# A change to a kernel

A Trainium2 kernel in raw Bass. Each change is traced through the code before it is run; then its result is given, and at the end why.

## The inputs

From the reference program:

~~~python
kernel_name = 'mk_macaron_d1_jaxref_r8_9120e1'
_drawn_inputs = setup_inputs
def setup_inputs(seed: int=0):
    np.random.seed(seed)
    _w = jnp.asarray
    def _L0_attn_setup():
        import jax, jax.numpy as jnp
        import numpy as np
        import math
        NUM_HEADS = 16
        ROPE_BASE = 10000.0
        def _rope_cos_sin(seq_len, head_dim, dtype):
            half = head_dim // 2
            inv_freq = 1.0 / ROPE_BASE ** (jnp.arange(0, head_dim, 2, dtype=jnp.float32) / head_dim)
            t = jnp.arange(seq_len, dtype=jnp.float32)
            freqs = jnp.einsum('i,j->ij', t, inv_freq)
            cos = jnp.cos(freqs).astype(dtype)[None, None]
            sin = jnp.sin(freqs).astype(dtype)[None, None]
            return (cos, sin)
        def _apply_rope(x, cos, sin):
            half = x.shape[-1] // 2
            x1, x2 = (x[..., :half], x[..., half:])
            return jnp.concatenate([x1 * cos - x2 * sin, x2 * cos + x1 * sin], axis=-1)
        key = jax.random.key(seed)
        ks = jax.random.split(key, 5)
        B, S, H = (2, 256, 256)
        scale = 1.0 / math.sqrt(H)
        return {'hidden_states': jax.random.normal(ks[0], (B, S, H), dtype=jnp.float32), 'Wq': jax.random.normal(ks[1], (H, H), dtype=jnp.float32) * scale, 'Wk': jax.random.normal(ks[2], (H, H), dtype=jnp.float32) * scale, 'Wv': jax.random.normal(ks[3], (H, H), dtype=jnp.float32) * scale, 'Wo': jax.random.normal(ks[4], (H, H), dtype=jnp.float32) * scale}
    _L0_attn_in = _L0_attn_setup()
    def _L0_ffn_setup():
        import jax, jax.numpy as jnp
        import numpy as np
        B, S, D = (2, 128, 256)
        E, F, TOP_K = (8, 176, 2)
        key = jax.random.key(seed)
        k1, k2, k3, k4, k5 = jax.random.split(key, 5)
        scale = 0.02
        return {'hidden_states': jax.random.normal(k1, (B, S, D), jnp.float32), 'gate_w': jax.random.normal(k2, (E, D), jnp.float32) * scale, 'w_gate': jax.random.normal(k3, (E, D, F), jnp.float32) * scale, 'w_up': jax.random.normal(k4, (E, D, F), jnp.float32) * scale, 'w_down': jax.random.normal(k5, (E, F, D), jnp.float32) * scale}
    _L0_ffn_in = _L0_ffn_setup()
    _d = {'L0_attn_hidden_states': _L0_attn_in['hidden_states'], 'L0_attn_Wq': _L0_attn_in['Wq'], 'L0_attn_Wk': _L0_attn_in['Wk'], 'L0_attn_Wv': _L0_attn_in['Wv'], 'L0_attn_Wo': _L0_attn_in['Wo'], 'L0_ffn_gate_w': _L0_ffn_in['gate_w'], 'L0_ffn_w_gate': _L0_ffn_in['w_gate'], 'L0_ffn_w_up': _L0_ffn_in['w_up'], 'L0_ffn_w_down': _L0_ffn_in['w_down']}
    _x0 = _d['L0_attn_hidden_states']
    _d['L0_attn_hidden_states'] = jax.random.normal(jax.random.fold_in(jax.random.key(seed), 1), (4, 1024, 256), dtype=_x0.dtype)
    del _x0
    return _d
def setup_inputs(seed=0):
    import zlib
    import numpy as np
    out = dict(_drawn_inputs(seed))
    spreads = {}
    factors = {'L0_ffn_gate_w': 6.682,
     'L0_ffn_w_gate': 5.861,
     'L0_ffn_w_up': 5.803,
     'L0_ffn_w_down': 5.792}
    for name, (base, spread) in spreads.items():
        noise = np.random.default_rng([zlib.crc32(name.encode()), seed]).standard_normal(out[name].shape)
        drawn = base * np.exp(spread * noise) if base else spread * noise
        out[name] = jnp.asarray(drawn.astype(out[name].dtype))
    for name, factor in factors.items():
        out[name] = (out[name] * factor).astype(out[name].dtype)
    return out
~~~

## The kernel

This version passes the check below. Parts that the changes do not touch are left out, as marked.

~~~python
from contextlib import ExitStack
import numpy as np
import concourse.bass as bass
from concourse import mybir
from concourse.alu_op_type import AluOpType as ALU
F32 = mybir.dt.float32
F32R = mybir.dt.float32r
BF16 = mybir.dt.bfloat16
I32 = mybir.dt.int32
U32 = mybir.dt.uint32
ACT = mybir.ActivationFunctionType
AX = mybir.AxisListType
P = 128
B, S, D = 4, 1024, 256
T = B * S
NT = T // P
TB = S // P
KD = D // P
E, F, TOPK = 8, 176, 2
FH = F // 2
SLOT_TILES = TOPK * NT + E - 1
DEEP = 8
EPS = 1e-5
NH, HD = 16, 16
HG = 4
NG = NH // HG
HALF = 512
NEG = -3.0e38
EMPTY = 1.0e6
CONST_WIDTHS = [("ident", 128), ("before", 128), ("mask", 512), ("cos", NT * HD), ("sin", NT * HD),
                ("below", E), ("count", 128), ("pair1", TOPK * NT)]
CONST_AT = {}
for _name, _w in CONST_WIDTHS:
    CONST_AT[_name] = (sum(w for _, w in CONST_WIDTHS[:len(CONST_AT)]), _w)
CONST_N = sum(w for _, w in CONST_WIDTHS)
def constants():
    c = np.zeros((P, CONST_N), np.float32)
    def put(name, value):
        at, w = CONST_AT[name]
# ... lines 40 to 57 left out
    def __init__(self, eng, sem):
        self.eng, self.sem, self.n = eng, sem, 0
# ... lines 60 to 62 left out
    def wait(self):
        self.eng.wait_ge(self.sem, self.n)
# ... lines 65 to 68 left out
    def __init__(self, dve, sem, stats, mv, x_sb, variance, mean):
        self.dve, self.sem, self.stats, self.mv, self.x_sb, self.variance, self.mean = dve, sem, stats, mv, x_sb, variance, mean
    def tile(self, t, u):
        self.dve.bn_stats(self.stats[:, u, :], self.x_sb[:, t, :]).then_inc(self.sem, 1)
# ... lines 73 to 75 left out
        at = 4 * (i % 2)
# ... lines 77 to 95 left out
class Semaphores:
    def __init__(self, nc):
        self.nc, self.taken = nc, []
    def __enter__(self):
        return self
    def new(self, name):
        self.taken.append(self.nc.alloc_semaphore(name=name))
        return self.taken[-1]
# ... lines 104 to 106 left out
def ffn_phase(nc, tag, cst, x_sb, rstd, nmr, w_mix, gate_sb, w_gate, w_up, w_down, xn_dram, y_dram, spare, out):
    ctx = ExitStack()
    with Semaphores(nc) as sems, ctx:
        def sb(name, shape, dt=F32):
            return ctx.enter_context(nc.sbuf_tensor(f"{tag}_{name}", shape, dt))
        def pb(name, shape, dt=F32):
            return ctx.enter_context(nc.psum_tensor(f"{tag}_{name}", shape, dt))
        def sem(name):
            return sems.new(f"{tag}_{name}")
        carved = [0]
        def carve(rows, *shape):
            n = int(np.prod(shape))
            at, carved[0] = carved[0], carved[0] + n
            assert carved[0] <= T // P * D
            names = "abcd"[:len(shape)]
            return spare[0:rows, at:at + n].rearrange(f"p ({' '.join(names)}) -> p {' '.join(names)}", **dict(zip(names, shape)))
        gu_hi = sb("gu_hi", [P, E, KD, 2 * F], F32R)
# ... lines 124 to 151 left out
        EIGHTS = SLOT_TILES // 8 + 2
# ... lines 153 to 211 left out
        def gu_src(w, e):
            return w[e, :, :].rearrange("(k p) f -> p k f", p=P)
# ... lines 214 to 216 left out
        def is_tile(j):
            return not isinstance(j, int) or 0 <= j < SLOT_TILES
        def is_token_tile(t):
            return not isinstance(t, int) or 0 <= t < NT
        @block.sync
        def _(sp):
            def load_weights(e):
                if e >= 2:
                    sp.wait_ge(w_parts, 2 * (e - 1))
                sp.dma_start(gu_raw[:, e % 2, :, 0:F], gu_src(w_gate, e)).then_inc(gu_in[e % 2], 16)
                sp.dma_start(gu_raw[:, e % 2, :, F:2 * F], gu_src(w_up, e)).then_inc(gu_in[e % 2], 16)
                sp.dma_start(dn_raw[:, e % 2, :, :], w_down[e, :, :].rearrange("(c p) d -> p c d", p=FH)).then_inc(dn_in[e % 2], 16)
            load_weights(0)
            load_weights(1)
            for t in range(NT):
                sp.wait_ge(xn_ready, t + 1)
                sp.dma_start(xn_dram[t * P:(t + 1) * P, :], xn[:, t % 8, :]).then_inc(xn_stored[t % 8], 16)
                if t % 5 == 4 and t // 5 + 2 < E:
                    load_weights(t // 5 + 2)
            for q in range(DEEP):
                sp.wait_ge(scattered[q], 16 * len(range(q, SLOT_TILES, DEEP)))
            if out is not None:
                for t in range(NT):
                    sp.wait_ge(mixed, t - 7 + 8)
                    sp.dma_start(yb[:, t % 8, :, :].rearrange("p c d -> p (c d)"),
                                 y_dram[t * P * TOPK:(t + 1) * P * TOPK, :].rearrange("(p c) d -> p (c d)", c=TOPK)
                                 ).then_inc(y_in[t % 8], 16)
                for q in range(4):
                    sp.wait_ge(mixed, 8 + 8 * (q + 1))
                    sp.dma_start(out[q * 8 * P:(q + 1) * 8 * P, :].rearrange("(t p) d -> p t d", p=P),
                                 x_sb[:, 8 * q:8 * q + 8, :]).then_inc(out_stored, 16)
                sp.wait_ge(out_stored, 64)
        @block.gpsimd
        def _(pool):
            own = Own(pool, w_own)
            norm_factors(pool, own, minus_half, rstd, nmr, moments)
            for e in range(E):
                pool.wait_ge(gu_in[e % 2], 32 * (e // 2 + 1))
                own.then_wait(pool.tensor_copy(gu_hi[:, e, :, :], gu_raw[:, e % 2, :, :]))
                pool.tensor_tensor(gu_lo[:, e, :, :], gu_raw[:, e % 2, :, :], gu_hi[:, e, :, :].bitcast(F32),
                                   ALU.subtract).then_inc(w_parts, 1)
                pool.wait_ge(dn_in[e % 2], 16 * (e // 2 + 1))
                own.then_wait(pool.tensor_copy(dn_hi[:, e, :, :], dn_raw[:, e % 2, :, :]))
                pool.tensor_tensor(dn_lo[:, e, :, :], dn_raw[:, e % 2, :, :], dn_hi[:, e, :, :].bitcast(F32),
                                   ALU.subtract).then_inc(w_parts, 1)
            for u in range(8):
                pool.wait_ge(xn_stored[u], 16 * (NT // 8))
            pool.wait_ge(xn_turned, NT)
            pool.memset(xg, 0.0).then_inc(pool_init, 1)
            pool.wait_ge(pool_init, 1)
            pool.wait_ge(slots_ready, 1)
            last_token, last_pair = pool.to_reg(T - 1), pool.to_reg(TOPK * T - 1)
            def gather(slot, token):
                pool.indirect_dma_start(xg[:, slot, :], None, xn_dram, bass.IndirectOffsetOnAxis(ap=token, axis=0),
                                        bounds_check=last_token, oob_is_err=False).then_inc(gathered[slot], 16)
            def scatter(j, slot, pair):
                pool.wait_ge(y_out, j + 1)
                pool.indirect_dma_start(y_dram, bass.IndirectOffsetOnAxis(ap=pair, axis=0), y_sb[:, slot, :], None,
                                        bounds_check=last_pair, oob_is_err=False).then_inc(scattered[slot], 16)
            def step(j, u, token, pair):
                if token is not None:
                    wait(pool, xT_ready, j + 2)
                    gather((j + DEEP + 1) % DEEP, token)
                if pair is not None:
                    scatter(j - 2, (j - 2) % DEEP, pair)
            def fixed_step(j):
                step(j, j % 4, token_i[:, j + DEEP + 1:j + DEEP + 2] if is_tile(j + DEEP + 1) else None, pair_i[:, j - 2:j - 1] if is_tile(j - 2) else None)
            for j in range(-DEEP - 1, SLOT_TILES + 2):
                fixed_step(j)
# ... lines 286 to 297 left out
            own.inc(dve.tensor_copy(before_bf[:], cst("before")))
# ... lines 299 to 301 left out
            def over_experts(x):
                return x.unsqueeze(2).to_broadcast(by_tile)
# ... lines 304 to 526 left out
def known(n, *values):
    return isinstance(n, int) and n in values
def wait(eng, semaphore, value):
    if not isinstance(value, int) or value > 0:
        eng.wait_ge(semaphore, value)
YB = 4
RTS = 3
AHEAD = 8
UNITS1 = [(h, i, k0, n) for h in range(HG) for i in range(TB)
          for k0, n in ([(0, P * (i + 1))] if i < TB // 2 else [(0, HALF), (HALF, P * (i + 1) - HALF)])]
UNITS2 = [(half, j, max(HALF * half, P * j), HALF * (half + 1) - max(HALF * half, P * j), pair)
          for half in range(2) for j in range(4 * half + 4) for pair in range(2)]
N1, N2, NV = len(UNITS1), len(UNITS2), len(UNITS2) // 2
CUTS = [n for n, (half, j, _, _, _) in enumerate(UNITS2) if j >= 4 * half]
LAG = 3
TERMS = [(0, 0), (0, 1), (0, 2), (1, 0), (1, 1), (2, 0)]
RUNS = [(0, 3), (3, 2), (5, 1)]
MAX_ROW = len(TERMS) * HD
ROWS = MAX_ROW + 2
RING = 4
def first_pass_schedule():
    times = [nq + (V_SHARE * UNITS2[s - LAG][3] if s % 2 and s >= LAG else 0) for s, (_, _, _, nq, _) in enumerate(UNITS2)]
    done, total, all_keys = sum(times[:MAX_STEP]), sum(times), sum(n for _, _, _, n in UNITS1)
    at = all_keys * (1 - done / total)
    r, keys, ahead, steps = 0, 0, 1, []
    while keys < at:
        keys += UNITS1[r][3]
        r += 1
    early = r
    for time in times:
        at += time * all_keys / total
        units = []
        while keys < at - 1e-6 and (ahead == 1 or r < early):
            units.append((ahead, r))
            keys += UNITS1[r][3]
            r += 1
            if r == N1:
                r, ahead = 0, 2
        steps.append(units)
    while r < early:
        steps[-1].append((2, r))
        r += 1
    return steps, early
SPLIT = 2
V_SHARE = 1.0
MAX_STEP = 16
STEPS, EARLY = first_pass_schedule()
assert sum(len(u) for u in STEPS) == N1
MAX_STEP = [s for s, u in enumerate(STEPS) if (1, N1 - 1) in u][0]
PASSED = [[("scores", ahead, r) for ahead, r in units] for units in STEPS]
PASSED[LAG + 2].append(("sums", -1, 1))
PASSED[12].append(("sums", 0, 0))
PASSED[MAX_STEP + 2].append(("maxima", 1, 0))
PER_GROUP = sum(len(x) for x in PASSED)
assert PER_GROUP % 3 == 0 and MAX_STEP + 4 < N2
class Stacks:
    def __init__(self, ctx, nc, sems, qk_dram):
        def sb(name, shape):
            return ctx.enter_context(nc.sbuf_tensor(f"st_{name}", shape, BF16))
        self.qk_dram = qk_dram
        self.q = [sb(f"q{i}", [ROWS, HG, S]) for i in range(RING)]
        self.k = [sb(f"k{i}", [ROWS, HG, S]) for i in range(RING)]
        self.filled = sems.new("st_filled")
        self.loaded = [sems.new(f"st_loaded{i}") for i in range(RING)]
        self.stored = [sems.new(f"st_stored{u}") for u in range(RTS)]
        self.rT_hi, self.rT_mid, self.rT_lo = (
            ctx.enter_context(nc.sbuf_tensor(f"st_rT_{part}", [P, RTS, 2 * KD, 2 * P], BF16)) for part in ("hi", "mid", "lo"))
    def fill(self, dve):
        for k in self.k:
            dve.memset(k[MAX_ROW:ROWS, :, :].rearrange("p h s -> p (h s)"), 1.0).then_inc(self.filled, 1)
    def row(self, stack, part):
        return stack[MAX_ROW + part:MAX_ROW + part + 1, :, :].rearrange("o h (i s) -> o (h i) s", s=P)
    def wait_stored(self, sp, batch):
        for u in range(RTS):
            sp.wait_ge(self.stored[u], 48 * len(range(u, TB // 2 * (batch + 1), RTS)))
    def load(self, sp, g, b, which=range(6)):
        issue = 0
        for qk, stack in ((0, self.q[b]), (1, self.k[b])):
            parts = self.qk_dram.rearrange("z b c (f r) s -> z (b c f) r s", f=2)[:, bass.ds((g // NG) * 2 * NG + g % NG + qk * NG, 1), :, :]
            parts = parts.rearrange("z o (j h) s -> (z o) j (h s)", j=HD)
            for first, n in RUNS:
                part = TERMS[first][qk]
                src = parts[part:part + 1].to_broadcast([n, HD, HG * S]) if qk == 0 else parts[part:part + n]
                issue += 1
                if issue - 1 in which:
                    sp.dma_start(stack[HD * first:HD * (first + n), :, :].rearrange("p h s -> p (h s)"), src).then_inc(self.loaded[b], 16)
def projection_phase(nc, cst, x_sb, rstd, nmr, w_mix, y_dram, v_sb, qkv_hi, qkv_lo, qk_dram, stacks):
    ctx = ExitStack()
    with Semaphores(nc) as sems, ctx:
        def sb(name, shape, dt=F32):
            return ctx.enter_context(nc.sbuf_tensor(f"p_{name}", shape, dt))
        def pb(name, shape, dt=F32):
            return ctx.enter_context(nc.psum_tensor(f"p_{name}", shape, dt))
        def sem(name):
            return sems.new(f"p_{name}")
        QK = 2 * D
        minus_half = sb("minus_half", [P, 4])
        yb = sb("yb", [P, YB, TOPK, D])
        stats, mv = sb("stats", [P, 8, 6]), sb("mv", [P, 8, 2])
        xn = sb("xn", [P, 2, D])
        xT_hi = sb("xT_hi", [P, 2, KD, P], F32R)
        xT_lo = sb("xT_lo", [P, 2, KD, P], F32R)
        by_cos = sb("by_cos", [P, 2, QK])
        by_sin = sb("by_sin", [P, 2, QK])
        roped = sb("roped", [P, 2, QK])
        rT_hi, rT_mid, rT_lo = stacks.rT_hi, stacks.rT_mid, stacks.rT_lo
        rT_rest = sb("rT_rest", [P, 2, 2 * KD, P])
        ps_xT = [pb(f"ps_xT{i}", [P, KD, P]) for i in range(2)]
        ps_qk = [pb(f"ps_qk{i}", [P, QK]) for i in range(2)]
        ps_v = [pb(f"ps_v{i}", [P, D]) for i in range(2)]
        ps_rT = [pb(f"ps_rT{i}", [P, 2 * KD, P]) for i in range(2)]
        pool_own, moments = sem("pool_own"), sem("moments")
        xn_ready, xT_ready, xhi_ready, xlo_ready = sem("xn_ready"), sem("xT_ready"), sem("xhi_ready"), sem("xlo_ready")
        qkv_ready, v_out, angled, roped_ready = sem("qkv_ready"), sem("v_out"), sem("angled"), sem("roped_ready")
        rT_ready, rhi_ready, rest_ready, rmid_ready, rlo_ready = (
            sem("rT_ready"), sem("rhi_ready"), sem("rest_ready"), sem("rmid_ready"), sem("rlo_ready"))
        stored = stacks.stored
        y_in = [sem(f"y_in{i}") for i in range(YB)]
        weighted, begun, mixed, stats_own, var_ready = sem("weighted"), sem("begun"), sem("mixed"), sem("stats_own"), sem("var_ready")
        block = ctx.enter_context(nc.Block())
        def tiles(eng, step):
            for t in range(-AHEAD - 1, NT + 3):
                step(t, t % 8)
        def is_tile(t):
            return not isinstance(t, int) or 0 <= t < NT
        def beside(rT, u):
            return rT[:, u // 2 % RTS, :, P * (u % 2):P * (u % 2) + P]
        @block.sync
        def _(sp):
            def load_y(t):
                wait(sp, mixed, t - YB + 1)
                sp.dma_start(yb[:, t % YB, :, :].rearrange("p c d -> p (c d)"),
                             y_dram[t * P * TOPK:(t + 1) * P * TOPK, :].rearrange("(p c) d -> p (c d)", c=TOPK)).then_inc(y_in[t % YB], 16)
            def store(pair):
                b, u = pair // (TB // 2), pair % (TB // 2)
                sp.wait_ge(rlo_ready, 2 * pair + 2)
                for part, rT in enumerate((rT_hi, rT_mid, rT_lo)):
                    to = qk_dram[part, b, :, :, 2 * P * u:2 * P * (u + 1)]
                    sp.dma_start(to.rearrange("c r s -> r c s"), rT[:, pair % RTS, :, :]).then_inc(stored[pair % RTS], 16)
            def load_stacks(n):
                g, part = n // (2 * len(RUNS)), n % (2 * len(RUNS))
                if n == 0:
                    stacks.wait_stored(sp, 0)
                stacks.load(sp, g, g, range(part, part + 1))
            def step(t, u):
                if is_tile(t + AHEAD + 3):
                    load_y(t + AHEAD + 3)
                if t >= 5 and t % 2 == 1:
                    store((t - 5) // 2)
                if t >= 14 and t % 2 == 0:
                    load_stacks((t - 14) // 2)
            for t in range(2):
                load_y(t)
            tiles(sp, step)
            store(NT // 2 - 1)
            load_stacks(4 * len(RUNS) - 1)
        @block.gpsimd
        def _(pool):
            own = Own(pool, pool_own)
            own.then_wait(pool.memset(minus_half[:], -0.5))
            def mix_first(t):
                pool.wait_ge(weighted, t + 1)
                pool.tensor_tensor(x_sb[:, t, :], yb[:, t % YB, 0, :], x_sb[:, t, :], ALU.add).then_inc(begun, 1)
            def norm_factors_of(i):
                four = slice(4 * i, 4 * i + 4)
                pool.wait_ge(var_ready, i + 1)
                own.then_wait(pool.tensor_tensor(rstd[:, four], rstd[:, four], minus_half[:], ALU.pow))
                pool.tensor_tensor(nmr[:, four], nmr[:, four], rstd[:, four], ALU.mult).then_inc(moments, 1)
            def r_low(t, u):
                pool.wait_ge(rmid_ready, t + 1)
                pool.tensor_tensor(beside(rT_lo, u), rT_rest[:, u % 2, :, :], beside(rT_mid, u), ALU.subtract).then_inc(rlo_ready, 1)
            def add(t, b):
                pool.wait_ge(angled, t + 1)
                wait(pool, rT_ready, t - 1)
                pool.tensor_tensor(roped[:, b, :].rearrange("p (a j h) -> p a h j", j=HD, h=HG),
                                   by_cos[:, b, :].rearrange("p (a h j) -> p a h j", j=HD, h=HG),
                                   by_sin[:, b, :].rearrange("p (a h j) -> p a h j", j=HD, h=HG), ALU.add).then_inc(roped_ready, 1)
            def step(t, u):
                if t % 4 == 1 and is_tile(t + 3):
                    norm_factors_of((t + 3) // 4)
                if is_tile(t + AHEAD + 1):
                    mix_first(t + AHEAD + 1)
                if is_tile(t):
                    add(t, u % 2)
                if is_tile(t - 3):
                    r_low(t - 3, t - 3)
            tiles(pool, step)
        @block.vector
        def _(dve):
            def x_low(t, b):
                dve.wait_ge(xhi_ready, t + 1)
                wait(dve, qkv_ready, t - 1)
                dve.tensor_tensor(xT_lo[:, b, :, :], ps_xT[b][:], xT_hi[:, b, :, :].bitcast(F32), ALU.subtract).then_inc(xlo_ready, 1)
            def turn_angles(t, b):
                dve.wait_ge(qkv_ready, t + 1)
                wait(dve, roped_ready, t - 1)
                halves = [P, 2 * NH, HD]
                cos = cst("cos").rearrange("p (t d) -> p t d", d=HD)[:, bass.ds(t, 1), :].to_broadcast(halves)
                sin = cst("sin").rearrange("p (t d) -> p t d", d=HD)[:, bass.ds(t, 1), :].to_broadcast(halves)
                x = ps_qk[b][:].rearrange("p (h d) -> p h d", d=HD)
                dve.tensor_tensor(by_cos[:, b, :].rearrange("p (h d) -> p h d", d=HD), x, cos, ALU.mult)
                y = by_sin[:, b, :].rearrange("p (h d) -> p h d", d=HD)
                dve.tensor_tensor(y[:, :, 0:HD // 2], x[:, :, HD // 2:HD], sin[:, :, 0:HD // 2], ALU.mult)
                dve.tensor_tensor(y[:, :, HD // 2:HD], x[:, :, 0:HD // 2], sin[:, :, HD // 2:HD], ALU.mult).then_inc(angled, 1)
            def rest(t, u):
                dve.wait_ge(rhi_ready, t + 1)
                wait(dve, rlo_ready, t - 1)
                dve.tensor_tensor(rT_rest[:, u % 2, :, :], ps_rT[u % 2][:], beside(rT_hi, u), ALU.subtract).then_inc(rest_ready, 1)
            stacks.fill(dve)
            moments_of = Moments(dve, stats_own, stats, mv, x_sb, rstd, nmr)
            def mix_second(t):
                dve.wait_ge(begun, t + 1)
                dve.scalar_tensor_tensor(x_sb[:, t, :], yb[:, t % YB, 1, :], w_mix[:, 1, t:t + 1], x_sb[:, t, :],
                                         ALU.mult, ALU.add).then_inc(mixed, 1)
            def step(t, u):
                if t >= 0 and is_tile(t + 1):
                    x_low(t + 1, (u + 1) % 2)
                if is_tile(t):
                    turn_angles(t, u % 2)
                if is_tile(t + AHEAD):
                    mix_second(t + AHEAD)
                if is_tile(t - 2):
                    rest(t - 2, t - 2)
                if is_tile(t + AHEAD - 1):
                    dve.wait_ge(mixed, t + AHEAD)
                    moments_of.tile(t + AHEAD - 1, (t + AHEAD - 1) % 8)
                    if (t + AHEAD) % 4 == 0:
                        moments_of.four((t + AHEAD) // 4 - 1, var_ready)
                if t == -1:
                    x_low(0, 0)
            tiles(dve, step)
        @block.scalar
        def _(act):
            def weigh(t):
                act.wait_ge(y_in[t % YB], 16 * (t // YB + 1))
                first = yb[:, t % YB, 0, :]
                act.activation(first, first, ACT.Copy, scale=w_mix[:, 0, t:t + 1]).then_inc(weighted, 1)
            def normalise(t, b):
                act.wait_ge(moments, t // 4 + 1)
                wait(act, xT_ready, t - 1)
                act.activation(xn[:, b, :], x_sb[:, t, :], ACT.Identity, bias=nmr[:, bass.ds(t, 1)], scale=rstd[:, bass.ds(t, 1)]).then_inc(xn_ready, 1)
            def x_high(t, b):
                act.wait_ge(xT_ready, t + 1)
                wait(act, qkv_ready, t - 1)
                act.activation(xT_hi[:, b, :, :], ps_xT[b][:], ACT.Copy).then_inc(xhi_ready, 1)
            def v_copy(t, b):
                act.wait_ge(qkv_ready, t + 1)
                act.activation(v_sb[:, bass.ds(t // TB, 1), :, bass.ds(t % TB, 1), :].rearrange("p b g t d -> p (b t) g d"),
                               ps_v[b][:].rearrange("p (a g d) -> p a g d", a=1, g=NG), ACT.Copy).then_inc(v_out, 1)
            def r_high(t, u):
                act.wait_ge(rT_ready, t + 1)
                if t % 2 == 0 and t // 2 >= RTS:
                    act.wait_ge(stored[t // 2 % RTS], 48 * (t // 2 // RTS))
                act.activation(beside(rT_hi, u), ps_rT[u % 2][:], ACT.Copy).then_inc(rhi_ready, 1)
            def r_mid(t, u):
                act.wait_ge(rest_ready, t + 1)
                act.activation(beside(rT_mid, u), rT_rest[:, u % 2, :, :], ACT.Copy).then_inc(rmid_ready, 1)
            def step(t, u):
                b = u % 2
                if is_tile(t + AHEAD + 1):
                    weigh(t + AHEAD + 1)
                if is_tile(t + 2):
                    normalise(t + 2, b)
                if is_tile(t + 1):
                    x_high(t + 1, 1 - b)
                if is_tile(t):
                    v_copy(t, b)
                if is_tile(t - 2):
                    r_high(t - 2, t - 2)
                if is_tile(t - 3):
                    r_mid(t - 3, t - 3)
            tiles(act, step)
        @block.tensor
        def _(pe):
            ident = cst("ident")
            def turn_x(t, b):
                pe.wait_ge(xn_ready, t + 1)
                wait(pe, xlo_ready, t - 1)
                for k in range(KD):
                    mm = pe.transpose(ps_xT[b][:, k, :], xn[:, b, k * P:(k + 1) * P], ident)
                mm.then_inc(xT_ready, 1)
            def project(t, b):
                pe.wait_ge(xlo_ready, t + 1)
                wait(pe, angled, t - 1)
                wait(pe, v_out, t - 1)
                n = 0
                for k in range(KD):
                    for x_part, w_part in ((xT_hi, qkv_hi), (xT_hi, qkv_lo), (xT_lo, qkv_hi)):
                        n += 1
                        pe.matmul(ps_qk[b][:], x_part[:, b, k, :], w_part[:, k, 0:QK], start=(n == 1), stop=(n == 3 * KD))
                        mm = pe.matmul(ps_v[b][:], x_part[:, b, k, :], w_part[:, k, QK:QK + D], start=(n == 1), stop=(n == 3 * KD))
                mm.then_inc(qkv_ready, 1)
            def turn_r(t, b):
                pe.wait_ge(roped_ready, t + 1)
                wait(pe, rest_ready, t - 1)
                for c in range(2 * KD):
                    mm = pe.transpose(ps_rT[b][:, c, :], roped[:, b, c * P:(c + 1) * P], ident)
                mm.then_inc(rT_ready, 1)
            def step(t, u):
                b = u % 2
                if is_tile(t + 1):
                    turn_x(t + 1, 1 - b)
                if is_tile(t):
                    project(t, b)
                if is_tile(t - 2):
                    turn_r(t - 2, b)
            tiles(pe, step)
def attention_phase(nc, cst, v_sb, stacks):
    ctx = ExitStack()
    with Semaphores(nc) as sems, ctx:
        def sb(name, shape, dt=F32):
            return ctx.enter_context(nc.sbuf_tensor(f"a_{name}", shape, dt))
        def pb(name, shape, dt=F32):
            return ctx.enter_context(nc.psum_tensor(f"a_{name}", shape, dt))
        def sem(name):
            return sems.new(f"a_{name}")
        q_st, k_st = stacks.q, stacks.k
        v_st = [sb(f"v_st{i}", [P, TB, HG, 2 * HD]) for i in range(2)]
        probs = sb("probs", [P, 4, 2, HALF])
# ... lines 846 to 854 left out
        padded = sem("padded")
        max_in = [sem(f"max_in{i}") for i in range(RING)]
        v_copied, max_high = sem("v_copied"), sem("max_high")
        stack_in = stacks.loaded
        scored, exp_done, cut_done, pv_done = sem("scored"), sem("exp_done"), sem("cut_done"), sem("pv_done")
        passed, taken, max_ready, max_row_ready = sem("passed"), sem("taken"), sem("max_ready"), sem("max_row_ready")
        ctx_out, ctx_turned, recip_ready = sem("ctx_out"), sem("ctx_turned"), sem("recip_ready")
        block = ctx.enter_context(nc.Block())
        NGR = B * NG
        LOADS = 16 * 2 * len(RUNS)
        def groups(eng, group):
            group(0, 0)
            for i in range(0, NGR // RING - 1):
                for r in range(RING):
                    group(RING * i + r + 1, (r + 1) % RING)
            for g in range(NGR - 3, NGR):
                group(g, g % RING)
        def is_last(g):
            return isinstance(g, int) and g == NGR - 1
        def exists(g):
            return not isinstance(g, int) or 0 <= g < NGR
        def is_first(g):
            return isinstance(g, int) and g == 0
        BEFORE = N1 + 1 + EARLY
        def passed_before(g):
            if isinstance(g, int):
                return BEFORE + sum(exists(p + ahead) for p in range(g) for x in PASSED for _, ahead, _ in x)
            return (g - 1) * PER_GROUP + BEFORE + PER_GROUP - 1
        TOTAL = passed_before(NGR)
        def passed_in(g):
            number = passed_before(g)
            bank = number if isinstance(g, int) else passed_before(1)
            k, steps = 0, []
            for x in PASSED:
                steps.append([])
                for kind, ahead, r in x:
                    if exists(g + ahead):
                        steps[-1].append((kind, ahead, r, number + k, (bank + k) % 3))
                        k += 1
            return steps
        @block.sync
        def _(sp):
            def send_max(g, b):
                sp.wait_ge(max_row_ready, g + 1)
                for part in range(2):
                    sp.dma_start(stacks.row(q_st[b], part), max_row[:, part, :]).then_inc(max_in[b], 16)
            stacks.load(sp, 2, 2)
            send_max(0, 0)
            def group(g, b):
                if not (isinstance(g, int) and g > NGR - RING):
                    wait(sp, scored, N2 * g)
                    stacks.wait_stored(sp, (g + RING - 1) // NG)
                    stacks.load(sp, g + RING - 1, (b + RING - 1) % RING)
                if not is_last(g):
                    send_max(g + 1, (b + 1) % RING)
            groups(sp, group)
        @block.gpsimd
        def _(pool):
            def copy_v(g, b):
                wait(pool, pv_done, NV * (g - 1))
                pool.tensor_copy(v_st[b % 2][:, :, :, 0:HD],
                                 v_sb[:].rearrange("p b g t d -> p (b g) t d")[:, bass.ds(g, 1), :, :]
                                 .rearrange("p o t (h d) -> p (o t) h d", d=HD)).then_inc(v_copied, 1)
            copy_v(0, 0)
            zero = pool.to_reg(0.0)
            def group(g, b):
                for c, n in enumerate(CUTS):
                    pool.wait_ge(exp_done, N2 * g + n + 1)
                    tri = probs[:, n % 4, :, 0:P]
                    pool.affine_select(out=tri, in_=tri, compare_op=ALU.is_ge, fill=zero, base=0, pattern=[[0, 2], [1, P]],
                                       channel_multiplier=-1).then_inc(cut_done, 1)
                    if c == 8 and not is_last(g):
                        copy_v(g + 1, (b + 1) % 2)
            groups(pool, group)
        @block.vector
        def _(dve):
            def read_unit(b, r, n, bank):
                h, i, k0, nk = UNITS1[r]
                dve.wait_ge(passed, n + 1)
                if not known(n, 0, 1, 2):
                    dve.wait_ge(taken, n - 2)
                ps = ps_m[bank][:, 0:nk]
                at = max_a[:, b % 2, h, i:i + 1] if k0 == 0 else max_b[:, b % 2, h, i - 4:i - 3]
                if k0 + nk == P * (i + 1):
                    dve.tensor_tensor_reduce(unused[:, bank, 0:nk], ps, cst("mask")[:, HALF - nk:HALF], 1.0, NEG, ALU.add, ALU.max, at).then_inc(taken, 1)
                else:
                    dve.tensor_reduce(at, ps, AX.X, ALU.max).then_inc(taken, 1)
                if r == N1 - 1:
                    dve.wait_ge(taken, n + 1)
                    late = max_a[:, b % 2, :, TB // 2:TB]
                    dve.tensor_tensor(late, late, max_b[:, b % 2, :, :], ALU.max).then_inc(max_ready, 1)
            def rows_of_max(g, n, bank):
                dve.wait_ge(passed, n + 1)
                turned = ps_m[bank][0:HG * TB, 0:P]
                dve.tensor_scalar(max_row[:, 0, :], turned, -1.0, None, ALU.mult).then_inc(max_high, 1)
                dve.wait_ge(max_high, g + 1)
                dve.scalar_tensor_tensor(max_row[:, 1, :], turned, -1.0, max_row[:, 0, :], ALU.mult, ALU.subtract).then_inc(taken, 1)
                dve.wait_ge(taken, n + 1)
                dve.sem_inc(max_row_ready, 1)
            def divide(g, half, n, bank):
                dve.wait_ge(passed, n + 1)
                sums = ps_m[bank][:].rearrange("p (i h d) -> p i h d", i=4, h=HG)
                dve.wait_ge(taken, n - 1)
                dve.reciprocal(recip[:, half, :, :], sums[:, :, :, HD]).then_inc(recip_ready, 1)
                dve.wait_ge(recip_ready, 2 * g + half + 1)
                to = v_sb[:].rearrange("p b g t d -> p (b g) t d")[:, bass.ds(g, 1), 4 * half:4 * half + 4, :]
                to = to.rearrange("p o t (h d) -> p (o t) h d", d=HD)
                dve.tensor_tensor(to, sums[:, :, :, 0:HD], recip[:, half, :, :].unsqueeze(3).to_broadcast([P, 4, HG, HD]), ALU.mult).then_inc(taken, 1)
            for b in range(2):
                dve.memset(v_st[b][:, :, :, HD:HD + 1], 1.0)
                dve.memset(v_st[b][:, :, :, HD + 1:2 * HD], 0.0).then_inc(padded, 1)
            for r in range(N1):
                read_unit(0, r, r, r % 3)
            rows_of_max(0, N1, N1 % 3)
            for r in range(EARLY):
                read_unit(1, r, N1 + 1 + r, (N1 + 1 + r) % 3)
            def group(g, b):
                for step in passed_in(g):
                    for kind, ahead, r, n, bank in step:
                        if kind == "scores":
                            read_unit((b + ahead) % RING, r, n, bank)
                        elif kind == "sums":
                            divide(g + ahead, r, n, bank)
                        else:
                            rows_of_max(g + ahead, n, bank)
            groups(dve, group)
            divide(NGR - 1, 1, TOTAL, TOTAL % 3)
        @block.scalar
        def _(act):
            def evacuate(g, half, before):
                act.wait_ge(pv_done, NV * g + 4 + 8 * half)
                act.wait_ge(passed, before)
                act.activation(ctxT[:, half, :], ps_ctx[:], ACT.Copy).then_inc(ctx_out, 1)
            def group(g, b):
                for s, (half, j, q0, nq, pair) in enumerate(UNITS2):
                    if s == 2 and not is_first(g):
                        evacuate(g - 1, 1, passed_before(g))
                    if s == 10:
                        evacuate(g, 0, passed_before(g))
                    act.wait_ge(scored, N2 * g + s + 1)
                    if not (is_first(g) and s < 4):
                        act.wait_ge(pv_done, NV * g + s // 2 - 1)
                    act.activation(probs[:, s % 4, :, 0:nq], ps_s[s % 2][:, :, 0:nq], ACT.Exp, scale=float(HD) ** -0.5).then_inc(exp_done, 1)
            groups(act, group)
            evacuate(NGR - 1, 1, TOTAL)
        @block.tensor
        def _(pe):
            ident = cst("ident")
            def free(n):
                if not known(n, 0, 1, 2):
                    pe.wait_ge(taken, n - 2)
            def first_unit(b, r, n, bank):
                h, i, k0, nk = UNITS1[r]
                free(n)
                pe.matmul(ps_m[bank][:, 0:nk], q_st[b][0:MAX_ROW, h, P * i:P * i + P], k_st[b][0:MAX_ROW, h, k0:k0 + nk],
                          start=True, stop=True).then_inc(passed, 1)
            def turn_max(g, b, n, bank):
                free(n)
                pe.wait_ge(max_ready, g + 1)
                pe.transpose(ps_m[bank][0:HG * TB, 0:P], max_a[:, b % 2, :, :].rearrange("p h i -> p (h i)"), ident).then_inc(passed, 1)
            def second_unit(g, b, s):
                half, j, q0, nq, pair = UNITS2[s]
                if not (is_first(g) and s < 2):
                    pe.wait_ge(exp_done, N2 * g + s - 1)
                for n in range(2):
                    h = 2 * pair + n
                    mm = pe.matmul(ps_s[s % 2][:, n, 0:nq], k_st[b][:, h, P * j:P * j + P], q_st[b][:, h, q0:q0 + nq],
                                   start=True, stop=True)
                mm.then_inc(scored, 1)
            def times_v(g, b, v):
                half, j, q0, nq, _ = UNITS2[2 * v]
                pe.wait_ge(exp_done, N2 * g + 2 * v + 2)
                if 2 * v in CUTS:
                    pe.wait_ge(cut_done, len(CUTS) * g + CUTS.index(2 * v) + 2)
                if j == 0:
                    wait(pe, ctx_out, 2 * g + half)
                for h in range(HG):
                    mm = pe.matmul(ps_ctx[32 * h:32 * h + 32, q0 - HALF * half:HALF], v_st[b % 2][:, j, h, :],
                                   probs[:, (2 * v + h // 2) % 4, h % 2, 0:nq], start=(j == 0), stop=(j == 4 * half + 3),
                                   skip_group_check=True)
                mm.then_inc(pv_done, 1)
            def turn_ctx(g, half, n, bank):
                free(n)
                pe.wait_ge(ctx_out, 2 * g + half + 1)
                for i in range(4):
                    mm = pe.transpose(ps_m[bank][:, P * i:P * i + P], ctxT[:, half, P * i:P * i + P], ident)
                mm.then_inc(passed, 1)
            pe.wait_ge(stacks.filled, RING)
            pe.wait_ge(stack_in[0], LOADS)
            for r in range(N1):
                first_unit(0, r, r, r % 3)
            turn_max(0, 0, N1, N1 % 3)
            pe.wait_ge(padded, 2)
            pe.wait_ge(stack_in[1], LOADS)
            for r in range(EARLY):
                first_unit(1, r, N1 + 1 + r, (N1 + 1 + r) % 3)
            def group(g, b):
                def pass_on(step):
                    for kind, ahead, r, n, bank in step:
                        to = (b + ahead) % RING
                        if kind == "scores":
                            if r == 0:
                                pe.wait_ge(stack_in[to], turns(g + ahead, to) * LOADS)
                            first_unit(to, r, n, bank)
                        elif kind == "sums":
                            turn_ctx(g + ahead, r, n, bank)
                        else:
                            turn_max(g + ahead, to, n, bank)
                for s, step in enumerate(passed_in(g)):
                    if s == 0:
                        pe.wait_ge(max_in[b], turns(g, b) * 32)
                    second_unit(g, b, s)
                    if s == 1 and not is_first(g):
                        times_v(g - 1, (b - 1) % RING, NV - 1)
                    pass_on(step[:SPLIT])
                    if s % 2 == 1 and s >= LAG:
                        if s == LAG:
                            pe.wait_ge(v_copied, g + 1)
                        times_v(g, b, (s - LAG) // 2)
                    pass_on(step[SPLIT:])
            def turns(g, b):
                if isinstance(g, int):
                    return g // RING + 1
                return (g - b) // RING + 1
            groups(pe, group)
            times_v(NGR - 1, (NGR - 1) % RING, NV - 1)
            turn_ctx(NGR - 1, 1, TOTAL, TOTAL % 3)
def output_phase(nc, cst, x_sb, variance, mean, v_sb, wo_hi, wo_lo, out):
    ctx = ExitStack()
    with Semaphores(nc) as sems, ctx:
        def sb(name, shape, dt=F32):
            return ctx.enter_context(nc.sbuf_tensor(f"o_{name}", shape, dt))
        def pb(name, shape, dt=F32):
            return ctx.enter_context(nc.psum_tensor(f"o_{name}", shape, dt))
        def sem(name):
            return sems.new(f"o_{name}")
        cx = sb("cx", [P, 4, D])
        cT_hi = sb("cT_hi", [P, 4, KD, P], F32R)
        cT_lo = sb("cT_lo", [P, 4, KD, P], F32R)
        stats = sb("stats", [P, 8, 6])
        mv = sb("mv", [P, 8, 2])
        stats_own = sem("stats_own")
        ps_cT = [pb(f"ps_cT{i}", [P, KD, P]) for i in range(4)]
        ps_o = [pb(f"ps_o{i}", [P, D]) for i in range(2)]
        cx_ready, cT_ready, chi_ready, clo_ready, o_ready, summed = (
            sem("cx_ready"), sem("cT_ready"), sem("chi_ready"), sem("clo_ready"), sem("o_ready"), sem("summed"))
        out_stored = sem("out_stored")
        block = ctx.enter_context(nc.Block())
        def tiles(eng, step):
            for t in range(8):
                step(t, t % 4)
            for i in range(2, NT // 4 - 1):
                for u in range(4):
                    step(4 * i + u, u)
            for t in range(NT - 4, NT + 1):
                step(t, t % 4)
        def is_tile(t):
            return not isinstance(t, int) or 0 <= t < NT
        @block.sync
        def _(sp):
            if out is not None:
                sp.wait_ge(summed, NT)
                sp.dma_start(out.rearrange("(t p) d -> p t d", p=P), x_sb[:]).then_inc(out_stored, 16)
                sp.wait_ge(out_stored, 16)
        @block.tensor
        def _(pe):
            def turn(t, b):
                pe.wait_ge(cx_ready, t + 1)
                wait(pe, clo_ready, t - 3)
                for k in range(KD):
                    mm = pe.transpose(ps_cT[b][:, k, :], cx[:, b, k * P:(k + 1) * P], cst("ident"))
                mm.then_inc(cT_ready, 1)
            def product(t, u):
                b = u % 2
                pe.wait_ge(clo_ready, t + 1)
                wait(pe, summed, t - 1)
                n = 0
                for k in range(KD):
                    for c_part, w_part in ((cT_hi, wo_hi), (cT_hi, wo_lo), (cT_lo, wo_hi)):
                        n += 1
                        mm = pe.matmul(ps_o[b][:], c_part[:, u, k, :], w_part[:, k, :], start=(n == 1), stop=(n == 3 * KD))
                mm.then_inc(o_ready, 1)
            def step(t, u):
                if is_tile(t + 2):
                    turn(t + 2, (u + 2) % 4)
                if is_tile(t - 1):
                    product(t - 1, (u - 1) % 4)
            turn(0, 0)
            turn(1, 1)
            tiles(pe, step)
        @block.scalar
        def _(act):
            def fetch(t, b):
                wait(act, cT_ready, t - 3)
                act.activation(cx[:, b, :].rearrange("p (a g d) -> p a g d", a=1, g=NG),
                               v_sb[:, bass.ds(t // TB, 1), :, bass.ds(t % TB, 1), :].rearrange("p b g t d -> p (b t) g d"),
                               ACT.Copy).then_inc(cx_ready, 1)
            def high(t, b):
                act.wait_ge(cT_ready, t + 1)
                wait(act, o_ready, t - 3)
                act.activation(cT_hi[:, b, :, :], ps_cT[b][:], ACT.Copy).then_inc(chi_ready, 1)
            def step(t, u):
                if is_tile(t + 3):
                    fetch(t + 3, (u + 3) % 4)
                if is_tile(t):
                    high(t, u)
            for t in range(3):
                fetch(t, t)
            tiles(act, step)
        @block.vector
        def _(dve):
            def low(t, u):
                dve.wait_ge(chi_ready, t + 1)
                wait(dve, o_ready, t - 3)
                dve.tensor_tensor(cT_lo[:, u, :, :], ps_cT[u][:], cT_hi[:, u, :, :].bitcast(F32), ALU.subtract).then_inc(clo_ready, 1)
            def add(t, b):
                dve.wait_ge(o_ready, t + 1)
                dve.tensor_tensor(x_sb[:, t, :], ps_o[b][:], x_sb[:, t, :], ALU.add).then_inc(summed, 1)
            moments_of = Moments(dve, stats_own, stats, mv, x_sb, variance, mean)
            def step(i, u):
                t = 8 * i + u
                if is_tile(t):
                    low(t, u % 4)
                if is_tile(t - 2):
                    add(t - 2, u % 2)
                if is_tile(t - 3):
                    dve.wait_ge(summed, t - 2)
                    moments_of.tile(t - 3, (u - 3) % 8)
                    if u == 2:
                        moments_of.eight(i - 1)
            for u in range(8):
                step(0, u)
            for i in range(1, NT // 8):
                for u in range(8):
                    step(i, u)
            for u in range(3):
                step(NT // 8, u)
def setup_phase(nc, consts, x, gate_w, wq, wk, wv, wo, const_sb, x_sb, gate_sb, qkv_hi, qkv_lo, wo_hi, wo_lo, variance, mean):
    ctx = ExitStack()
    with ctx:
        raw = ctx.enter_context(nc.sbuf_tensor("s_raw", [P, 4, 2, D], F32))
        gate_raw = ctx.enter_context(nc.sbuf_tensor("s_gate_raw", [E, D], F32))
        ps = [ctx.enter_context(nc.psum_tensor(f"s_ps{i}", [P, 2, 2, P], F32)) for i in range(4)]
        ps_gate = ctx.enter_context(nc.psum_tensor("s_ps_gate", [P, KD, E], F32))
        consts_in = ctx.enter_context(nc.semaphore("s_consts_in"))
        w_in = [ctx.enter_context(nc.semaphore(f"s_w_in{i}")) for i in range(5)]
        stats = ctx.enter_context(nc.sbuf_tensor("s_stats", [P, 8, 6], F32))
        mv = ctx.enter_context(nc.sbuf_tensor("s_mv", [P, 8, 2], F32))
        x_in = [ctx.enter_context(nc.semaphore(f"s_x_in{q}")) for q in range(4)]
        stats_own = ctx.enter_context(nc.semaphore("s_stats_own"))
        turned = ctx.enter_context(nc.semaphore("s_turned"))
        hi_done = ctx.enter_context(nc.semaphore("s_hi_done"))
        lo_done = ctx.enter_context(nc.semaphore("s_lo_done"))
# ... lines 1208 to 1215 left out
        def load_x(eng, q):
            eng.dma_start(x_sb[:, 8 * q:8 * q + 8, :], x[8 * q * P:8 * (q + 1) * P, :].rearrange("(t p) d -> p t d", p=P)).then_inc(x_in[q], 16)
        @block.sync
        def _(sp):
            load_x(sp, 0)
            sp.dma_start(const_sb[:], consts).then_inc(consts_in, 16)
            sp.dma_start(gate_raw[:], gate_w).then_inc(w_in[4], 16)
            for m, w in enumerate((wq, wk, wv, wo)):
                sp.dma_start(raw[:, m, :, :], w.rearrange("(c p) h -> p c h", p=P)).then_inc(w_in[m], 16)
        @block.scalar
        def _(act):
            for q in range(1, 4):
                load_x(act, q)
            for m in range(4):
                act.wait_ge(turned, m + 2)
                act.activation(parts(m)[0].rearrange("p k (c o) -> p k c o", c=2), ps[m][:], ACT.Copy).then_inc(hi_done, 1)
        @block.tensor
        def _(pe):
            pe.wait_ge(consts_in, 16)
            pe.wait_ge(w_in[4], 16)
            for k in range(KD):
                mm = pe.transpose(ps_gate[:, k, :], gate_raw[:, k * P:(k + 1) * P], cst("ident")[0:E, 0:E])
            mm.then_inc(turned, 1)
            for m in range(4):
                pe.wait_ge(w_in[m], 16)
                for k in range(KD):
                    for c in range(2):
                        mm = pe.transpose(ps[m][:, k, c, :], raw[:, m, c, k * P:(k + 1) * P], cst("ident"))
                mm.then_inc(turned, 1)
        @block.vector
        def _(dve):
            moments_of = Moments(dve, stats_own, stats, mv, x_sb, variance, mean)
            for q in range(4):
                dve.wait_ge(x_in[q], 16)
                for u in range(8):
                    moments_of.tile(8 * q + u, u)
                moments_of.eight(q)
            dve.wait_ge(turned, 1)
            dve.tensor_copy(gate_sb[:], ps_gate[:])
            for m in range(4):
                dve.wait_ge(hi_done, m + 1)
                hi, lo = parts(m)
                dve.tensor_tensor(lo.rearrange("p k (c o) -> p k c o", c=2), ps[m][:],
                                  hi.bitcast(F32).rearrange("p k (c o) -> p k c o", c=2), ALU.subtract).then_inc(lo_done, 1)
def program(nc, consts, x, gate_w, w_gate, w_up, w_down, wq, wk, wv, wo, out, phases=("ffn1", "attn", "ffn2")):
    ctx = ExitStack()
    with ctx:
        def sb(name, shape, dt=F32):
            return ctx.enter_context(nc.sbuf_tensor(name, shape, dt))
# ... lines 1265 to 1270 left out
        xn_dram = nc.dram_tensor("xn_dram", [T, D], F32, kind="Internal").ap()
        y_dram = nc.dram_tensor("y_dram", [T * TOPK, D], F32, kind="Internal").ap()
        qk_dram = nc.dram_tensor("qk_dram", [3, B, 2 * KD, P, S], BF16, kind="Internal").ap()
# ... lines 1274 to 1285 left out
        if "attn" in phases:
            with Semaphores(nc) as sems, ExitStack() as stacks_ctx:
                stacks = Stacks(stacks_ctx, nc, sems, qk_dram)
                projection_phase(nc, cst, x_sb, rstd, nmr, w_mix, y_dram, v_sb, qkv_hi, qkv_lo, qk_dram, stacks)
                attention_phase(nc, cst, v_sb, stacks)
            output_phase(nc, cst, x_sb, rstd, nmr, v_sb, wo_hi, wo_lo, out if last == "attn" else None)
        if "ffn2" in phases:
            ffn_phase(nc, "f2", cst, x_sb, rstd, nmr, w_mix, gate_sb, w_gate, w_up, w_down, xn_dram, y_dram, spare, out)
INPUTS = ["L0_attn_hidden_states", "L0_ffn_gate_w", "L0_ffn_w_gate", "L0_ffn_w_up", "L0_ffn_w_down",
          "L0_attn_Wq", "L0_attn_Wk", "L0_attn_Wv", "L0_attn_Wo"]
def kernel(**inputs):
# ... lines 1297 to 1301 left out
    args = [nc.dram_tensor(name, a.shape, mybir.dt.from_np(a.dtype), kind="ExternalInput").ap() for name, a in arrays.items()]
    out = nc.dram_tensor("out", (B, S, D), F32, kind="ExternalOutput").ap()
# ... lines 1304 to 1306 left out
~~~

## The check

Each version is built for the chip and then run in the instruction-level simulator with its race detector on. The run must end, and the outputs must be finite and agree with the reference within bounds. A version can fail by a data race, a semaphore race, a deadlock, NaN or inf, wrong values, a read of memory that it has not written, or a refusal by the build. The simulator fills memory that was never written with NaN and refuses most reads of bytes that still belong to an earlier tile.

## Change 1, to the kernel above

~~~diff
--- before.py
+++ after.py
@@ -591,9 +591,9 @@
         self.stored = [sems.new(f"st_stored{u}") for u in range(RTS)]
         self.rT_hi, self.rT_mid, self.rT_lo = (
             ctx.enter_context(nc.sbuf_tensor(f"st_rT_{part}", [P, RTS, 2 * KD, 2 * P], BF16)) for part in ("hi", "mid", "lo"))
-    def fill(self, dve):
+    def fill(self, pool):
         for k in self.k:
-            dve.memset(k[MAX_ROW:ROWS, :, :].rearrange("p h s -> p (h s)"), 1.0).then_inc(self.filled, 1)
+            pool.memset(k[MAX_ROW:ROWS, :, :].rearrange("p h s -> p (h s)"), 1.0).then_inc(self.filled, 1)
     def row(self, stack, part):
         return stack[MAX_ROW + part:MAX_ROW + part + 1, :, :].rearrange("o h (i s) -> o (h i) s", s=P)
     def wait_stored(self, sp, batch):
@@ -673,13 +673,12 @@
                     load_y(t + AHEAD + 3)
                 if t >= 5 and t % 2 == 1:
                     store((t - 5) // 2)
-                if t >= 14 and t % 2 == 0:
-                    load_stacks((t - 14) // 2)
+                if 0 <= t - 14 < 4 * len(RUNS):
+                    load_stacks(t - 14)
             for t in range(2):
                 load_y(t)
             tiles(sp, step)
             store(NT // 2 - 1)
-            load_stacks(4 * len(RUNS) - 1)
         @block.gpsimd
         def _(pool):
             own = Own(pool, pool_own)
@@ -732,7 +731,6 @@
                 dve.wait_ge(rhi_ready, t + 1)
                 wait(dve, rlo_ready, t - 1)
                 dve.tensor_tensor(rT_rest[:, u % 2, :, :], ps_rT[u % 2][:], beside(rT_hi, u), ALU.subtract).then_inc(rest_ready, 1)
-            stacks.fill(dve)
             moments_of = Moments(dve, stats_own, stats, mv, x_sb, rstd, nmr)
             def mix_second(t):
                 dve.wait_ge(begun, t + 1)
@@ -915,6 +913,7 @@
                 pool.tensor_copy(v_st[b % 2][:, :, :, 0:HD],
                                  v_sb[:].rearrange("p b g t d -> p (b g) t d")[:, bass.ds(g, 1), :, :]
                                  .rearrange("p o t (h d) -> p (o t) h d", d=HD)).then_inc(v_copied, 1)
+            stacks.fill(pool)
             copy_v(0, 0)
             zero = pool.to_reg(0.0)
             def group(g, b):
@@ -1039,7 +1038,6 @@
                 for i in range(4):
                     mm = pe.transpose(ps_m[bank][:, P * i:P * i + P], ctxT[:, half, P * i:P * i + P], ident)
                 mm.then_inc(passed, 1)
-            pe.wait_ge(stacks.filled, RING)
             pe.wait_ge(stack_in[0], LOADS)
             for r in range(N1):
                 first_unit(0, r, r, r % 3)
@@ -1062,6 +1060,7 @@
                             turn_max(g + ahead, to, n, bank)
                 for s, step in enumerate(passed_in(g)):
                     if s == 0:
+                        pe.wait_ge(stacks.filled, min(g + 1, RING))
                         pe.wait_ge(max_in[b], turns(g, b) * 32)
                     second_unit(g, b, s)
                     if s == 1 and not is_first(g):
~~~

### Trace

1. The hunks, in order.
- `Stacks.fill`: the four memsets of 1.0 into `k[MAX_ROW:ROWS]` (partitions 96 and 97 of `st_k0..3`, bf16) are issued on `pool` instead of `dve`; semaphore `filled`.
- Projection, sync `step`: `load_stacks(n)` is issued at every t from 14 to 25 instead of every second t, and the trailing `load_stacks(11)` is removed; touches `qk_dram`, `q[0..1]`, `k[0..1]`, `loaded[0..1]`, `stored`.
- Projection, vector: `stacks.fill(dve)` is removed.
- Attention, gpsimd: `stacks.fill(pool)` is added before `copy_v(0, 0)`.
- Attention, tensor: `pe.wait_ge(stacks.filled, RING)` is removed from the top.
- Attention, tensor: `pe.wait_ge(stacks.filled, min(g + 1, RING))` is added at `s == 0` of each group.

2. Are the same loads issued? Constants: NT = 32, TB = 8, NG = 4, `len(RUNS)` = 3, MAX_ROW = 6·16 = 96, ROWS = 98. Before the change, even t from 14 to 34 gave n = 0..10 and the tail gave n = 11. After it, `0 <= t - 14 < 12` gives t = 14..25 and n = 0..11, all inside `range(-9, 35)`. With `g, part = n // 6, n % 6`: t=14 gives (0,0), t=19 gives (0,5), t=20 gives (1,0), t=25 gives (1,5). Each call passes `range(part, part + 1)`, so one DMA is issued. `loaded[0]` and `loaded[1]` each receive 6·16 = 96, equal to `LOADS = 16 * 2 * 3`. Both are waited on only at the full 96 for the first turn.

3. Is the source in `qk_dram` complete when the loads start? For g = 0 and 1, `g // NG` = 0, so both read batch 0. Batch 0 is written by pairs 0..3 (`b = pair // 4`), stored at t = 5, 7, 9, 11. At n = 0, `wait_stored(sp, 0)` waits for `stored[0] >= 48 * len(range(0, 4, 3))` = 96, `stored[1] >= 48` and `stored[2] >= 48`. Pairs 0 and 3 feed `stored[0]`, pair 1 feeds `stored[1]`, pair 2 feeds `stored[2]`. All twelve loads are issued by `sp` after this wait.

4. Can another store fill those counts? Pair 4 is issued at t=13, before the wait at t=14, and also increments `stored[1]`. It first waits for `rlo_ready >= 10`, which needs `r_low(9)`, and that follows `r_high(8)` through `rmid_ready`, `rest_ready` and `rhi_ready`. `r_high(8)` has `act.wait_ge(stored[4 % 3], 48 * (4 // 3))`, that is `stored[1] >= 48`. Pair 1 has therefore landed before pair 4 is issued. Pair 3 is gated the same way by `r_high(6)` waiting for `stored[0] >= 48`, and pair 6 is not issued until t=17. The counts are unambiguous.

5. Do the earlier loads collide with anything in projection? They write partitions 0..95 of the stacks (`HD * first : HD * (first + n)` gives 0:48, 48:80, 80:96). No other projection instruction touches those tensors now. Stores from t=13 on write batches 1..3 of `qk_dram`, disjoint from batch 0. Loads n ≥ 1 carry no wait, so `sp` gains no new blocking point. `store(15)` is now the last `sp` instruction; its completion is awaited in attention at g=9, where `wait_stored(sp, 3)` asks for `stored[0] >= 48 * len(range(0, 16, 3))` = 288, from pairs 0, 3, 6, 9, 12 and 15.

6. Is the memset legal on GpSimd? The Trainium skill, "GPSIMD Engine Reference", lists `memset` among the engine's operations and bars PSUM only. The operand is SBUF, bf16, starts at partition 96 (a quadrant start), and spans 2 partitions by HG·S = 4096 elements. Partitions come from dim 0 alone. No tensor is added, so no space sum is needed.

7. Who reads rows 96 and 97 of `k`, and when? `first_unit` reads `k_st[b][0:MAX_ROW, ...]`, so it never touches them. The removed wait at the top guarded nothing that `first_unit` or `turn_max` reads. `second_unit` reads `k_st[b][:, h, ...]`, all 98 rows. `groups` calls `group(0, 0)`, then g = 1..12 with b = g % 4, then g = 13..15; every g is a Python int, so `min` is well formed. The waits are: g=0 needs `filled >= 1` for k0, g=1 needs 2 for k1, g=2 needs 3 for k2, and g=3 through 15 need 4. Each wait precedes the first `second_unit` of its group. `fill` writes k0, k1, k2, k3 in that order.

8. Does `filled >= 1` mean that k0 is written, and not another stack? All four increments come from one engine's compute instructions. The same GPSIMD page warns that consecutive Pool instructions are no barrier between the Q7 cores. It also states that core k serves partitions 16k..16k+15 and that an instruction completes when its writes have landed for all eight cores. Partitions 96 and 97 belong to core 6 in all four memsets. The Trainium skill, "TensorE: Matmul & The Clock Gate", states that GPSIMD is strict FIFO per Q7. Every core finishes memset 0 before memset 1, so the n-th increment belongs to the n-th memset and the partial wait is met by one definite increment.

9. Do the memsets race with the stack loads? `stacks.load(sp, 2, 2)` and the load for g+3 = 3 at g=0 write `k[2]` and `k[3]` while the memsets may be running. The DMAs cover partitions 0..95 and the memsets partitions 96..97, so no byte is shared. `send_max` writes rows 96 and 97 of `q_st`, not `k_st`. The ones are written once and never overwritten, so there is no write after a read.

10. Neighbours and deadlock. On `pool` the memsets carry no wait and stand first in the block. The next instruction, `copy_v(0, 0)`, reads `v_sb` and writes `v_st[0]`, neither touched by the memsets; its `wait(pool, pv_done, -12)` is skipped. `filled` reaches 4 without depending on any engine, so the PE waits cannot close a cycle. On `dve` the removed block held no waits, and its increments moved with it; `filled` still totals 4. The semaphore comes from `program`'s `Semaphores`, which encloses both phases. `Semaphores.__exit__` and part of `program` are left out, and nothing is assumed of them.

11. Weighing. The twelve loads keep their count, sources and guard, the values are unchanged, and no cycle appears. The riskiest new access is `second_unit`'s read of `k_st[b]` rows 96 and 97 after a partial count of `filled`; it is closed by `pe.wait_ge(stacks.filled, min(g + 1, RING))` together with the in-order completion of step 8. The next risk is the GpSimd memset at partition 96, which step 6 found legal. The forecast is that the version passes.

Verdict before the run: it passes the check (chance of passing: 88 in 100).

### Result

The version failed with a data race.

~~~text
RaceCondition: Serialization hazard (Pool instruction with Q7 core 0 writing SBUF partitions 96-111 then Pool instruction with Q7 core 6 writing SBUF partitions 96-111): the earlier instruction is Pool instruction #306 and engine Pool is only synchronized with Pool instructions through #302 when the current instruction issues; two Q7 cores both reading, or both writing, the same 16 SBUF partitions at the same time can corrupt data and hang the Pool engine (seen on trn2 hardware). Make the Pool engine wait for the earlier instruction's completion before it issues the current one.
Earlier instruction:
I-9814 :  PL Memset out=[dt.bfloat16@st_k3_set+393216:[[4096, 2], [1, 4096]]] mode=Const constant=16256  update:S[st_filled]++1
Current instruction:
I-9815 :  PL TensorCopy out=[dt.float32@a_v_st0_set:[[1024, 128], [32, 32], [1, 16]]] in=[dt.float32@v_sb_set:[[8192, 128], [1, 512]]]  update:S[a_v_copied]++1
~~~

## Trying a fix

The message sets Pool instruction #306, the memset of `st_k3`, against the `TensorCopy` of `copy_v(0, 0)`; Pool is synchronized only through #302. Q7 cores are counted from the operand's start partition: the memsets start at 96, so core 0 serves partitions 96 and 97, not core 6 as step 8 held. The copy into `v_st0` starts at partition 0, so its core 6 writes 96-111. The added `stacks.fill(pool)` directly before `copy_v(0, 0)` sets this off; step 10 compared only tensors. Distinct bytes do not help. A repair must make Pool wait for all four memsets before the copy. The four share core 0 and need no wait among themselves. One wait at the call site suffices; the other printed Pool compute operands start at partition 0.

~~~diff
--- before.py
+++ after.py
@@ -915,4 +915,5 @@
                                  .rearrange("p o t (h d) -> p (o t) h d", d=HD)).then_inc(v_copied, 1)
             stacks.fill(pool)
+            pool.wait_ge(stacks.filled, RING)
             copy_v(0, 0)
             zero = pool.to_reg(0.0)
~~~

`filled` reaches RING = 4 only when all four memsets have completed, so `copy_v(0, 0)` issues after #306. No other instruction increments `filled`, and the memsets wait on nothing, so no deadlock is added. No space is used. The remaining risk is a fault hidden so far, chiefly the PE's partial counts of `filled`; the increments come in order from one engine and one core, so that should hold. Chance of passing: 90 in 100.

The patched version passed the check.

The run confirms that completed memsets before `copy_v(0, 0)` satisfy the check; the patched version was not run on a chip. This cures the fault and keeps the whole change; it gives up the overlap of the memsets with that copy. "A repair must make Pool wait for all four memsets before the copy" is too strong: the copy could go first, with the memsets held until it completes, and the first `affine_select`, which also writes all 128 partitions, held until the memsets complete.

## Why change 1 failed

The rule that decides the case comes from the message: two Q7 cores must not both write, or both read, the same 16 partitions at once, whether or not the bytes are shared. The Trainium skill, "GPSIMD Engine Reference", agrees that consecutive Pool instructions are no barrier.

In the passing kernel the memsets ran on `dve`, so none of them stood before this copy on Pool.

The message reports corruption and hangs seen on trn2; this version was not run on a chip.

The trace in hindsight. Step 10 reached the pair and closed it on bytes alone: `copy_v(0, 0)` "reads `v_sb` and writes `v_st[0]`, neither touched by the memsets". It even noted that the copy's wait is skipped, so nothing separated the two.

Step 8 is false where it says: "Partitions 96 and 97 belong to core 6 in all four memsets." It quoted the warning about consecutive Pool instructions but applied it only to the count of `filled`. That count held in the run of the patched version, which keeps the PE's partial waits; all four memsets share one core, though not the one that step 8 named.

The printed code showed the overlap in partitions, though not which core runs the memset: `k[MAX_ROW:ROWS, :, :]` has 2 partitions from 96, `v_st` has shape `[P, TB, HG, 2 * HD]`, and both cover partitions 96 and 97. Step 11 ranked the wrong access first.

To carry over. When a compute instruction is moved to GpSimd, count its Q7 cores from the operand's start partition and compare them with those of the Pool instructions that may still run beside it, before and after. Where two different cores would both read, or both write, the same 16 partitions, look for a completion wait between the two instructions, even when the tensors share no byte.
